# A change to a kernel

A Trainium2 kernel in raw Bass. Each change is traced through the code before it is run; then its result is given, and at the end why.

## The inputs

From the reference program:

~~~python
kernel_name = 'mk_decoder_preln_d2_seqx_r8_73dbb5'
~~~

The reference program's inputs, by name, type and shape:

~~~text
x: float32 [16, 56, 256]
ctx_2048: float32 [16, 1500, 256]
mask_BxSx4224_bf0: bool [16, 56, 528]
L0_attn_W_qkv: float32 [8192, 256]
L0_attn_W_z: float32 [4096, 256]
L0_attn_W_b: float32 [32, 256]
L0_attn_W_a: float32 [32, 256]
L0_attn_conv_w: float32 [8192, 4]
L0_attn_dt_bias: float32 [32]
L0_attn_A_log: float32 [32]
L0_attn_norm_w: float32 [128]
L0_attn_W_out: float32 [256, 4096]
L0_xattn_wq: float32 [256, 256]
L0_xattn_wk: float32 [256, 256]
L0_xattn_wv: float32 [256, 256]
L0_xattn_wo: float32 [256, 256]
L0_ffn_gate_w: float32 [8, 256]
L0_ffn_w1: float32 [8, 512, 256]
L0_ffn_w2: float32 [8, 256, 512]
L0_ffn_w3: float32 [8, 512, 256]
L1_attn_Wq: float32 [256, 256]
L1_attn_bq: float32 [256]
L1_attn_Wk: float32 [128, 256]
L1_attn_bk: float32 [128]
L1_attn_Wv: float32 [128, 256]
L1_attn_bv: float32 [128]
L1_attn_Wo: float32 [256, 256]
L1_attn_bo: float32 [256]
L1_attn_rand_matrix: float32 [8, 16]
L1_xattn_Wq: float32 [256, 2048]
L1_xattn_Wk: float32 [256, 512]
L1_xattn_Wv: float32 [256, 512]
L1_xattn_Wo: float32 [2048, 256]
L1_xattn_q_norm_w: float32 [128]
L1_xattn_k_norm_w: float32 [128]
L1_ffn_W_r: float32 [8, 256]
L1_ffn_b_r: float32 [8]
L1_ffn_W1: float32 [1024, 256]
L1_ffn_b1: float32 [1024]
L1_ffn_W2: float32 [256, 1024]
L1_ffn_b2: float32 [256]
L1_ffn_A1: float32 [8, 8, 256]
L1_ffn_B1: float32 [8, 1024, 8]
L1_ffn_A2: float32 [8, 8, 1024]
L1_ffn_B2: float32 [8, 256, 8]
~~~

## The kernel

This version passes the check below. Parts that the changes do not touch are left out, as marked.

~~~python
from collections import namedtuple
from contextlib import ExitStack
import numpy as np
import concourse.bass as bass
from concourse import mybir
F32 = mybir.dt.float32
F32R = mybir.dt.float32r
ALU = mybir.AluOpType
ACT = mybir.ActivationFunctionType
AX = mybir.AxisListType
BATCH, SEQ, HID = 16, 56, 256
PAIRS = BATCH // 2
PT = 2 * SEQ
TOK = BATCH * SEQ
HALF = TOK // 2
HPAIRS = PAIRS // 2
CC = HID // 128
BANK = 512
SPLIT_TERMS = ((0, 0), (0, 1), (1, 0))
NK, DK, NV, KC = 16, 128, 32, 4
VPK = NV // NK
GROUPS = 4
GK = NK // GROUPS
GV = GK * VPK
SYS = PAIRS * GV
UNITS = PAIRS * GV // 4
BLK = SEQ // 2
CTX, KT = 1500, 125
NKT = CTX // KT
KS = 500
NKS = CTX // KS
E0, F0 = 8, 512
ECUTS = TOK // 128
ETILES, WSLOTS, EROW = 2 * ECUTS + E0 - 1, 4, HID + 1
E1, R1, F1 = 8, 8, 1024
LSCALE = 2.0
AH, AHKV, AD = 16, 8, 16
AF = AD // 2
QKH = AH + AHKV
XH, XKV, XD = 16, 4, 128
XG = XH // XKV
SOLVE_TILES, ROUTED_TILES, PRODUCT_TILES = 30, (10, 6), 12
class Shared:
    pass
def sb(nc, ctx, name, shape, dt=F32):
    return ctx.enter_context(nc.sbuf_tensor(f"{name}_sb", list(shape), dt))
def pb(nc, ctx, name, banks):
    return ctx.enter_context(nc.psum_tensor(name, [128, banks, BANK], F32))
def sem(nc, ctx, name):
    handle = nc.alloc_semaphore(name)
    ctx.callback(nc.clear_and_free_semaphores, [handle])
    return handle
def sems(nc, ctx, tag, names, pairs="", slots=""):
    ctx.callback(nc.all_engine_barrier)
    found = [sem(nc, ctx, f"{tag}_{n}") for n in names.split()]
    found += [[sem(nc, ctx, f"{tag}_{n}{j}") for j in range(2)] for n in pairs.split()]
    found += [[sem(nc, ctx, f"{tag}_{n}{j}") for j in range(ContextValues.SLOTS)] for n in slots.split()]
    return namedtuple("Semaphores", f"{names} {pairs} {slots}")(*found)
def load_constants(nc, k, t):
    with ExitStack() as ctx:
        s = sems(nc, ctx, "init", "loaded filled")
        block = ctx.enter_context(nc.Block())
        @block.sync
        def _(sp):
            sp.dma_start(k.x[:], t["x"].rearrange("(p q) d -> q p d", q=PT)).then_inc(s.loaded, 16)
            sp.dma_start(k.ident[:], t["ident"]).then_inc(s.loaded, 16)
            sp.wait_ge(s.loaded, 32)
        @block.gpsimd
        def _(pool):
            nc.gpsimd.memset(k.ones[:], 1.0).then_inc(s.filled, 1)
            nc.gpsimd.memset(k.minus_half[:], -0.5).then_inc(s.filled, 1)
            nc.gpsimd.memset(k.half[:], 0.5).then_inc(s.filled, 1)
            nc.gpsimd.memset(k.eps6[:], 1e-6).then_inc(s.filled, 1)
            pool.wait_ge(s.filled, 4)
def store_result(nc, k, out):
    with ExitStack() as ctx:
        s = sems(nc, ctx, "end", "stored")
        block = ctx.enter_context(nc.Block())
        @block.sync
        def _(sp):
            sp.dma_start(out.rearrange("(p q) d -> q p d", q=PT), k.x[:]).then_inc(s.stored, 16)
            sp.wait_ge(s.stored, 16)
def layernorm(nc, k, tag, loads, early=(), keep=None):
    with ExitStack() as ctx:
        stats = sb(nc, ctx, f"{tag}_stats", [PT, PAIRS, 6])
        meanvar = sb(nc, ctx, f"{tag}_meanvar", [PT, PAIRS, 2])
        vareps = sb(nc, ctx, f"{tag}_vareps", [PT, PAIRS])
        rstd = sb(nc, ctx, f"{tag}_rstd", [PT, PAIRS])
        xn = keep if keep is not None else sb(nc, ctx, f"{tag}_xn", [PT, PAIRS, HID])
        ps = pb(nc, ctx, f"{tag}_ps", 4)
        s = sems(nc, ctx, tag, "loaded stats meanvar var_ready rstd_ready xn_ready turned copied")
        block = ctx.enter_context(nc.Block())
        @block.sync
        def _(sp):
            for dst, src in loads:
                sp.dma_start(dst, src).then_inc(s.loaded, 16)
            for dst, src, landed in early:
                sp.dma_start(dst, src).then_inc(landed, 16)
            sp.wait_ge(s.loaded, 16 * len(loads))
        @block.vector
        def _(dve):
            for p in range(PAIRS):
                nc.vector.bn_stats(stats[:, p, :], k.x[:, p, :]).then_inc(s.stats, 1)
            for p in range(PAIRS):
                dve.wait_ge(s.stats, p + 1)
                nc.vector.bn_aggr(meanvar[:, p, :], stats[:, p, :]).then_inc(s.meanvar, 1)
            dve.wait_ge(s.meanvar, PAIRS)
            nc.vector.tensor_scalar_add(vareps[:], meanvar[:, :, 1], 1e-5).then_inc(s.var_ready, 1)
            dve.wait_ge(s.rstd_ready, 1)
            for p in range(PAIRS):
                nc.vector.tensor_scalar(xn[:, p, :], k.x[:, p, :], meanvar[:, p, 0:1], rstd[:, p:p + 1],
                                        ALU.subtract, ALU.mult).then_inc(s.xn_ready, 1)
            for b in (1, 3):
                dve.wait_ge(s.turned, b + 1)
                nc.vector.tensor_copy(k.xnT[:, b % CC, (b // CC) * HALF:(b // CC + 1) * HALF],
                                      ps[:, b, 0:HALF]).then_inc(s.copied, 1)
        @block.gpsimd
        def _(pool):
            pool.wait_ge(s.var_ready, 1)
            nc.gpsimd.tensor_tensor(rstd[:], vareps[:], k.minus_half[0:PT, 0:PAIRS], ALU.pow)\
                .then_inc(s.rstd_ready, 1)
        @block.tensor
        def _(pe):
            for b in range(4):
                pe.wait_ge(s.xn_ready, HPAIRS * (b // CC + 1))
                for p in range(HPAIRS):
                    last = nc.tensor.transpose(ps[:, b, p * PT:(p + 1) * PT],
# ... lines 128 to 131 left out
        def _(act):
            for b in (0, 2):
                act.wait_ge(s.turned, b + 1)
                nc.scalar.copy(k.xnT[:, b % CC, (b // CC) * HALF:(b // CC + 1) * HALF],
# ... lines 136 to 139 left out
def gdn_gates(nc, k, t, gdn):
    with ExitStack() as ctx:
# ... lines 142 to 155 left out
        ps = pb(nc, ctx, "gg_ps", 1)
# ... lines 157 to 160 left out
        def _(pe):
            for p in range(PAIRS):
                for c in range(CC):
                    last = nc.tensor.matmul(psv[:, p, :], k.xnT[:, c, p * PT:(p + 1) * PT], wba[:, c, :],
# ... lines 165 to 197 left out
def gdn_project(nc, k, t, grp, s, ctx):
# ... lines 199 to 206 left out
    proj = pb(nc, ctx, "gp_proj", 4)
    psk = pb(nc, ctx, "gp_psk", 2)
    psv = pb(nc, ctx, "gp_psv", 2)
# ... lines 210 to 223 left out
    def _(pe):
        def project(h, n, q):
# ... lines 226 to 228 left out
            for c in range(CC):
                last = nc.tensor.matmul(proj[:, q % 4, 0:HALF], wt[h % 2][:, q // 2, c, :],
                                        k.xnT[:, c, (q % 2) * HALF:(q % 2 + 1) * HALF],
# ... lines 232 to 293 left out
    def _(dve):
        def convolve(h, n, tile):
            dve.wait_ge(s.evac, 8 * n + 2 * tile + 2)
            dst = conv[:, h % 2, tile, :].rearrange("c (b t) -> c b t", t=SEQ)
            for tap in range(KC - 1):
                if tap:
                    dve.wait_ge(s.conv_step, STEPS * n + 2 * tile + tap)
                done = s.conv_done if tap == KC - 2 else s.conv_step
# ... lines 302 to 304 left out
        def norms(h, n):
            dve.wait_ge(s.ssq, n + 1)
            dve.wait_ge(s.roots, 2 * n)
# ... lines 308 to 310 left out
            nc.vector.reciprocal(k.rnk2[:, h, :], nsq[:, 0, :]).then_inc(s.rnk2, 1)
# ... lines 312 to 317 left out
                                        k.kqmask[:].unsqueeze(1).broadcast_to([PT, 2, 2 * PT]),
                                        ALU.mult).then_inc(s.gm_done, 1)
        def values(h, n, tiles):
            dve.wait_ge(s.roots, 2 * n + 2)
            for q in tiles:
                dve.wait_ge(s.v_turned[h % 2], 4 * (grp * 2 + h // 2) + q + 1)
                nc.vector.tensor_tensor(k.v[:, h * VPK + q // 2, (q % 2) * HPAIRS:(q % 2 + 1) * HPAIRS, :],
                                        psv[0:PT, q % 2, :].rearrange("q (p d) -> q p d", p=HPAIRS),
                                        nk[:, (q % 2) * HPAIRS:(q % 2 + 1) * HPAIRS].unsqueeze(2)
                                        .broadcast_to([PT, HPAIRS, 128]), ALU.mult).then_inc(s.v_done, 1)
        nc.vector.memset(raw[:, :, :, 0:KC - 1], 0.0).then_inc(s.padded, 1)
        dve.wait_ge(s.padded, grp + 1)
        for new, old, n in heads():
            for part in range(4):
                if old is not None:
                    if part == 0:
                        norms(old, n - 1)
                    if part < 2:
                        mask(old, n - 1, (2 * part, 2 * part + 1))
                    else:
                        values(old, n - 1, (2 * part - 4, 2 * part - 3))
                if new is not None:
                    convolve(new, n, part)
    @block.gpsimd
    def _(pool):
        for new, old, n in heads():
            if old is not None:
                pool.wait_ge(s.nsq_ready, n)
                pool.wait_ge(s.v_done, 4 * (n - 1))
                nc.gpsimd.tensor_tensor(nk[:], nsq[:, 0, :], k.half[0:PT, 0:PAIRS], ALU.pow).then_inc(s.roots, 1)
                nc.gpsimd.tensor_tensor(k.rnq[:, old, :], nsq[:, 1, :], k.minus_half[0:PT, 0:PAIRS],
                                        ALU.pow).then_inc(s.roots, 1)
            if new is not None:
                pool.wait_ge(s.ssq, n)
                for which in range(2):
                    pool.wait_ge(s.conv_done, 4 * n + which + 1)
                    nc.gpsimd.tensor_tensor(sq[:, which, :], conv[:, new % 2, which, :], conv[:, new % 2, which, :],
                                            ALU.mult).then_inc(s.squared, 1)
class ContextValues:
    SLOTS = 3
    def __init__(self, nc, k, t, s, ctx, tag, ps, first, tiles_before):
        self.nc, self.k, self.t, self.s, self.ps = nc, k, t, s, ps
        self.first, self.first_piece, self.before = *first, tiles_before
        self.w = sb(nc, ctx, f"{tag}_wv", [128, CC, XKV * XD])
        self.raw = sb(nc, ctx, f"{tag}_vraw", [128, self.SLOTS, CC, 256])
        self.stage = sb(nc, ctx, f"{tag}_vstage", [128, 2, XKV * XD])
    def load_weights(self, sp):
        sp.dma_start(self.w[:], self.t["x_wv"]).then_inc(self.s.v_w, 16)
    def load(self, act, y):
        if y >= self.SLOTS:
            act.wait_ge(self.s.v_ps, self.before + 2 * (y - self.SLOTS + 1))
        act.dma_start(self.raw[:, y % self.SLOTS], self.t["c_pieces"][self.first_piece + y]).then_inc(self.s.v_raw[y % self.SLOTS], 16)
    def product(self, pe, x, uses_before):
        y = x // 2
        slot = y % self.SLOTS
        if x % 2 == 0:
            pe.wait_ge(self.s.v_raw[slot], uses_before * 16 + 16 * (y // self.SLOTS + 1))
        if x >= 2:
            pe.wait_ge(self.s.v_staged, self.before + x - 1)
        for c in range(CC):
            last = self.nc.tensor.matmul(self.ps[:, x % 2, :], self.raw[:, slot, c, x % 2 * KT:x % 2 * KT + 128],
                                         self.w[:, c, :], start=(c == 0), stop=(c == CC - 1))
        last.then_inc(self.s.v_ps, 1)
    def evict(self, act, x, tiles):
        act.wait_ge(self.s.v_ps, self.before + x + 1)
        if x >= 2:
            act.wait_ge(self.s.v_out[x % 2], self.before * 8 + 16 * (x // 2))
        self.nc.scalar.copy(self.stage[:, x % 2, :], self.ps[:, x % 2, :]).then_inc(self.s.v_staged, 1)
        act.wait_ge(self.s.v_staged, self.before + x + 1)
        act.dma_start(self.k.values_hbm[self.first + x], self.stage[:, x % 2, :])\
            .then_inc(self.s.v_out[x % 2], 16)
        if x % 2 and x // 2 + self.SLOTS < tiles // 2:
            self.load(act, x // 2 + self.SLOTS)
    def finish(self, eng, tiles):
        for j in range(2):
            eng.wait_ge(self.s.v_out[j], self.before * 8 + 8 * tiles)
def gdn_systems_and_solve(nc, k, t, grp, s, ctx):
    cs = sb(nc, ctx, "gs_cs", [PT, PAIRS, GV])
    wz = k.shared[:, 0:CC * 512].rearrange("c (k n) -> c k n", k=CC)
# ... lines 397 to 411 stand in the diff
        return grp * UNITS + u + 1
    def return_systems(eng, half):
        eng.wait_ge(s.t_out[half], 16 * (grp + 1))
        eng.wait_ge(s.zeroed, grp + 1)
        for b in range(2):
            r0 = half * SEQ + b * BLK
            eng.dma_start(k.tt[r0:r0 + BLK, :, r0:r0 + BLK],
                          k.scratch_t[half, b].rearrange("m r c -> r m c")).then_inc(s.t_in, 16)
    @block.sync
    def _(sp):
        made.load_weights(sp)
        sp.dma_start(wz, t["gdn_wz"][grp][:, :, 0:512]).then_inc(s.wz_in, 16)
        CHUNK = PAIRS // 4
        for part in range(4):
            for j in range(2):
                sp.wait_ge(s.apt[j], 4 * PAIRS * grp + 4 * CHUNK * (part + 1))
            m = slice(part * CHUNK * GV, (part + 1) * CHUNK * GV)
            for half in range(2):
                for b in range(2):
                    r0 = half * SEQ + b * BLK
                    sp.dma_start(k.scratch_a[half, b, m].rearrange("m r c -> r m c"),
                                 k.apt[r0:r0 + BLK, 0, m, r0:r0 + BLK]).then_inc(s.a_out, 16)
        sp.wait_ge(s.a_out, 256 * (grp + 1))
        for half in range(2):
            sp.dma_start(flat(asys[half * SYS:(half + 1) * SYS]),
                         k.scratch_a[half].rearrange("b m r c -> m b (r c)")).then_inc(s.a_in, 16)
        sp.wait_ge(s.z, upto(PAIRS - 1))
        sp.dma_start(wz, t["gdn_wz"][grp][:, :, 512:1024]).then_inc(s.wz_in, 16)
        sp.wait_ge(s.solved, (BLK - 1) * (grp + 1))
        for half in range(2):
            sp.dma_start(k.scratch_t[half].rearrange("b m r c -> m b (r c)"),
                         flat(tsys[half * SYS:(half + 1) * SYS])).then_inc(s.t_out[half], 16)
        return_systems(sp, 0)
    @block.gpsimd
    def _(pool):
        with pool.Fori(0, PAIRS) as p:
            for j in range(2):
                pool.wait_ge(s.emm[j], grp * PAIRS + p)
                nc.gpsimd.tensor_tensor(urhs[:, j], k.upto[:].unsqueeze(1).broadcast_to([PT, 4, PT]),
                                        k.logdecay[:, p, bass.ds(grp * GV + j * 4, 4)].unsqueeze(2)
                                        .broadcast_to([PT, 4, PT]), ALU.mult).then_inc(s.u_ready[j], 1)
        nc.gpsimd.memset(tsys[:], 0.0).then_inc(s.t_zero, 1)
        pool.wait_ge(s.t_zero, 2 * grp + 1)
        for j in range(2):
            pool.wait_ge(s.apt[j], 4 * PAIRS * (grp + 1))
        ones = k.ones[0:2 * SYS, 0:2 * BLK].rearrange("m (b r) -> m b r", b=2)
        nc.gpsimd.tensor_tensor(flat(tsys[:])[:, :, 0:BLK * BLK:BLK + 1], ones, ones, ALU.mult).then_inc(s.t_zero, 1)
        nc.gpsimd.memset(k.gmtt[:], 0.0).then_inc(s.zeroed, 1)
        made.finish(pool, TILES)
        pool.wait_ge(s.t_in, 64 * (grp + 1))
    @block.tensor
    def _(pe):
        for p in range(PAIRS):
            for j in range(2):
                pe.wait_ge(s.u_ready[j], grp * PAIRS + p + 1)
                pe.wait_ge(s.dec_ready[j], grp * PAIRS + p)
                nc.tensor.matmul(ps_e[0:PT, j, 0:4 * PT], k.after[:], urhs[:, j], start=True, stop=True)\
                    .then_inc(s.emm[j], 1)
            if p == 0:
                pe.wait_ge(s.v_w, 16 * grp + 16)
            made.product(pe, p, grp * (TILES // 2 // made.SLOTS))
        for q in range(2):
# ... lines 474 to 483 stand in the diff
                made.product(pe, x, grp * (TILES // 2 // made.SLOTS))
    @block.scalar
# ... lines 486 to 491 stand in the diff
                act.wait_ge(s.apt[j], 4 * (grp * PAIRS + p))
                nc.scalar.activation(dec[j][:, :, 1:], ps_e[0:PT, j, 0:4 * PT].rearrange("q (v w) -> q v w", v=4),
                                     ACT.Exp).then_inc(s.dec_ready[j], 1)
            made.evict(act, p, TILES)
        for q in range(2):
# ... lines 497 to 503 stand in the diff
    @block.vector
    def _(dve):
        nc.vector.memset(dec[0][:, :, 0:1], 1.0).then_inc(s.lead, 1)
        nc.vector.memset(dec[1][:, :, 0:1], 1.0).then_inc(s.lead, 1)
        nc.vector.tensor_tensor(cs[:].rearrange("q p (h e) -> q p h e", e=VPK),
                                k.beta[:, :, bass.ds(grp * GV, GV)].rearrange("q p (h e) -> q p h e", e=VPK),
                                k.rnk2[:].rearrange("q h p -> q p h").unsqueeze(3)
                                .broadcast_to([PT, PAIRS, GK, VPK]), ALU.mult).then_inc(s.lead, 1)
        with dve.Fori(0, PAIRS) as p:
            for j in range(2):
                dve.wait_ge(s.lead, 3 * grp + 3)
                dve.wait_ge(s.dec_ready[j], grp * PAIRS + p + 1)
                for v in range(4):
                    vh = j * 4 + v
                    nc.vector.scalar_tensor_tensor(
                        out=k.apt[:, :, bass.ds(p * GV + vh, 1), :].rearrange("q a m w -> q a (m w)"),
                        in0=overlap_view(dec[j], v, 2, PT), scalar=cs[:, p, vh:vh + 1],
# ... lines 521 to 535 stand in the diff
                .then_inc(s.solved, 1)
def gdn_output(nc, k, t, grp, s, ctx):
    rq = sb(nc, ctx, "go_rq", [PT, PAIRS, GV])
    rq2 = sb(nc, ctx, "go_rq2", [PT, PAIRS, GV])
    y = sb(nc, ctx, "go_y", [PT, 3, 512])
    d = sb(nc, ctx, "go_d", [PT, 2, 512])
    r = sb(nc, ctx, "go_r", [PT, 512])
    w = sb(nc, ctx, "go_w", [PT, 512])
    osq = sb(nc, ctx, "go_osq", [PT, 512])
    ssq = sb(nc, ctx, "go_ssq", [PT, 4])
    mean = sb(nc, ctx, "go_mean", [PT, 4])
    eps = sb(nc, ctx, "go_eps", [PT, 4])
    root = sb(nc, ctx, "go_root", [PT, 4])
    fac = sb(nc, ctx, "go_fac", [PT, 4])
    og = sb(nc, ctx, "go_og", [PT, 512])
    ogn = sb(nc, ctx, "go_ogn", [PT, 512])
    ogT = sb(nc, ctx, "go_ogT", [128, 2, 4 * PT])
    wo = sb(nc, ctx, "go_wo", [128, GV, HID])
    ps = pb(nc, ctx, "go_ps", 8)
    Y, R, W, O, T, OUT = (0, 1), (2, 3), 4, 5, 6, 7
    block = ctx.enter_context(nc.Block())
    def unit(u):
        return u // 2, u % 2, (u // 2) * GV + (u % 2) * 4
    def upto(u):
        return grp * UNITS + u + 1
    def quad(x):
        return x.rearrange("q (v n) -> q v n", v=4)
    @block.sync
    def _(sp):
        sp.dma_start(wo[:], t["gdn_wo"][grp]).then_inc(s.wo_in, 16)
        sp.dma_start(k.shared[:], t["gdn_w"][(grp + 1) * GK]).then_inc(s.w_in[0], 16)
    @block.tensor
    def _(pe):
        for i in range(UNITS + 6):
            u = i
            if u < UNITS:
                p, q, m = unit(u)
                if u >= 2:
                    pe.wait_ge(s.y_ready, upto(u - 2))
                    pe.wait_ge(s.d_ready, upto(u - 2))
                for v in range(4):
                    last = nc.tensor.matmul(ps[0:PT, Y[u % 2], v * 128:(v + 1) * 128], k.tt[:, m + v, :],
                                            k.v[:, q * 4 + v, p, :], start=True, stop=True)
                last.then_inc(s.y, 1)
            u = i - 1
            if 0 <= u < UNITS:
                p, q, m = unit(u)
                pe.wait_ge(s.y_ready, upto(u))
                if u >= 2:
                    pe.wait_ge(s.r_ready, upto(u - 2))
                for v in range(4):
                    last = nc.tensor.matmul(ps[0:PT, R[u % 2], v * 128:(v + 1) * 128], k.apt[:, 0, m + v, :],
                                            y[:, u % 3, v * 128:(v + 1) * 128], start=True, stop=True)
                last.then_inc(s.r, 1)
            u = i - 2
            if 0 <= u < UNITS:
                p, q, m = unit(u)
                pe.wait_ge(s.r_ready, upto(u))
                pe.wait_ge(s.w_ready, upto(u - 1))
                for v in range(4):
                    last = nc.tensor.matmul(ps[0:PT, W, v * 128:(v + 1) * 128], k.tt[:, m + v, :],
                                            r[:, v * 128:(v + 1) * 128], start=True, stop=True)
                last.then_inc(s.w, 1)
            u = i - 3
            if 0 <= u < UNITS:
                p, q, m = unit(u)
                pe.wait_ge(s.w_ready, upto(u))
                pe.wait_ge(s.og, upto(u - 1))
                pe.wait_ge(s.osq, upto(u - 1))
                for v in range(4):
                    last = nc.tensor.matmul(ps[0:PT, O, v * 128:(v + 1) * 128], k.apt[:, 1, m + v, :],
                                            w[:, v * 128:(v + 1) * 128], start=True, stop=True)
                last.then_inc(s.o, 1)
            u = i - 5
            if 0 <= u < UNITS:
                pe.wait_ge(s.ogn, upto(u))
                pe.wait_ge(s.ogT, upto(u - 1))
                for v in range(4):
                    last = nc.tensor.transpose(ps[:, T, v * PT:(v + 1) * PT], ogn[:, v * 128:(v + 1) * 128],
# ... lines 615 to 643 left out
            if u == 0:
                act.wait_ge(s.wo_in, 16 * grp + 16)
                nc.scalar.mul(wo[:], wo[:], k.normw[:]).then_inc(s.wo_scaled, 1)
            u = i - 5
            if 0 <= u < UNITS:
                act.wait_ge(s.turned, upto(u))
                if u >= 2:
                    act.wait_ge(s.out, upto(u - 2))
                nc.scalar.copy(ogT[:, u % 2, :], ps[:, T, 0:4 * PT]).then_inc(s.ogT, 1)
    @block.vector
    def _(dve):
        nc.vector.tensor_copy(rq[:].rearrange("q p (h e) -> q p h e", e=VPK),
                              k.rnq[:].rearrange("q h p -> q p h").unsqueeze(3)
                              .broadcast_to([PT, PAIRS, GK, VPK])).then_inc(s.rq, 1)
        dve.wait_ge(s.rq, 2 * grp + 1)
        nc.vector.scalar_tensor_tensor(out=rq2[:], in0=rq[:], scalar=1.0 / 128, in1=rq[:],
                                       op0=ALU.mult, op1=ALU.mult).then_inc(s.rq, 1)
        for i in range(UNITS + 6):
            u = i
            if u < UNITS:
                p, q, m = unit(u)
                dve.wait_ge(s.y_ready, upto(u))
                if u >= 2:
                    dve.wait_ge(s.r_ready, upto(u - 2))
                nc.vector.tensor_tensor(quad(d[:, u % 2, :]), k.v[:, q * 4:q * 4 + 4, p, :], quad(ps[0:PT, Y[u % 2], :]),
                                        ALU.subtract).then_inc(s.d_ready, 1)
            u = i - 1
            if 0 <= u < UNITS:
                dve.wait_ge(s.r, upto(u))
                dve.wait_ge(s.d_ready, upto(u))
                dve.wait_ge(s.w, upto(u - 1))
                nc.vector.tensor_tensor(r[:], ps[0:PT, R[u % 2], :], d[:, u % 2, :], ALU.add).then_inc(s.r_ready, 1)
            u = i - 2
            if 0 <= u < UNITS:
                dve.wait_ge(s.w, upto(u))
                dve.wait_ge(s.o, upto(u - 1))
                nc.vector.tensor_tensor(w[:], ps[0:PT, W, :], y[:, u % 3, :], ALU.add).then_inc(s.w_ready, 1)
            u = i - 3
            if 0 <= u < UNITS:
                dve.wait_ge(s.osq, upto(u))
                dve.wait_ge(s.mean, upto(u - 1))
                nc.vector.tensor_reduce(ssq[:], quad(osq[:]), AX.X, ALU.add).then_inc(s.ssq_o, 1)
                dve.wait_ge(s.ogn, upto(u - 1))
                nc.vector.tensor_tensor(og[:], ps[0:PT, O, :], k.gate[:, u, :], ALU.mult).then_inc(s.og, 1)
            u = i - 6
            if 0 <= u < UNITS and u % 2:
                p = u // 2
                dve.wait_ge(s.out, upto(u))
                nc.vector.tensor_tensor(k.x[:, p, :], k.x[:, p, :], ps[0:PT, OUT, 0:HID], ALU.add)\
                    .then_inc(s.added, 1)
    @block.gpsimd
    def _(pool):
        pool.wait_ge(s.rq, 2 * grp + 2)
        for i in range(UNITS + 6):
            u = i - 3
            if 0 <= u < UNITS:
                p, q, m = unit(u)
                pool.wait_ge(s.ssq_o, upto(u))
                nc.gpsimd.tensor_tensor(mean[:], ssq[:], rq2[:, p, q * 4:q * 4 + 4], ALU.mult).then_inc(s.mean, 1)
                pool.wait_ge(s.mean, upto(u))
                nc.gpsimd.tensor_tensor(eps[:], mean[:], k.eps6[0:PT, 0:4], ALU.add).then_inc(s.eps, 1)
                pool.wait_ge(s.eps, upto(u))
                nc.gpsimd.tensor_tensor(root[:], eps[:], k.minus_half[0:PT, 0:4], ALU.pow).then_inc(s.root, 1)
                pool.wait_ge(s.root, upto(u))
                nc.gpsimd.tensor_tensor(fac[:], root[:], rq[:, p, q * 4:q * 4 + 4], ALU.mult).then_inc(s.fac, 1)
                pool.wait_ge(s.fac, upto(u))
                pool.wait_ge(s.og, upto(u))
                pool.wait_ge(s.turned, upto(u - 1))
                nc.gpsimd.tensor_tensor(quad(ogn[:]), quad(og[:]), fac[:].unsqueeze(2).broadcast_to([PT, 4, 128]),
                                        ALU.mult).then_inc(s.ogn, 1)
        pool.wait_ge(s.w_in[0], 32 * grp + 48)
def gated_delta_rule(nc, k, t):
    with ExitStack() as ctx:
        k.beta = sb(nc, ctx, "beta", [PT, PAIRS, NV])
        k.logdecay = sb(nc, ctx, "logdecay", [PT, PAIRS, NV])
        k.after = sb(nc, ctx, "after", [PT, PT])
        k.upto = sb(nc, ctx, "upto", [PT, PT])
        k.kqmask = sb(nc, ctx, "kqmask", [PT, 2 * PT])
# ... lines 722 to 728 stand in the diff
        k.v = sb(nc, ctx, "values", [PT, GV, PAIRS, 128])
        k.gmtt = sb(nc, ctx, "gmtt", [PT, GK * PAIRS * 2 * PT])
        k.tt = k.gmtt[:].rearrange("q (m w) -> q m w", w=PT)
        k.apt = sb(nc, ctx, "apt", [PT, 2, SYS, PT])
        k.rnk2 = sb(nc, ctx, "rnk2", [PT, GK, PAIRS])
        k.rnq = sb(nc, ctx, "rnq", [PT, GK, PAIRS])
        k.scratch_a = nc.dram_tensor("scratch_a", [2, 2, SYS, BLK, BLK], F32, kind="Internal").ap()
        k.scratch_t = nc.dram_tensor("scratch_t", [2, 2, SYS, BLK, BLK], F32, kind="Internal").ap()
        with nc.Fori(0, GROUPS) as grp:
            with ExitStack() as inner:
                gdn_project(nc, k, t, grp, s, inner)
            with ExitStack() as both:
                k.gate = sb(nc, both, "gates", [PT, UNITS, 512])
                for part in (gdn_systems_and_solve, gdn_output):
                    with ExitStack() as inner:
                        part(nc, k, t, grp, s, inner)
def context_loads(k, t, p):
    for e in range(2):
        yield k.kvT[:, p % 2, e], t["c_ctxT"][2 * p + e][:, :, 0:CTX], k.ca.t_in[p % 2]
    for e in range(2):
        yield k.kv[:, p % 2, e], t["c_ctx"][2 * p + e], k.ca.n_in[p % 2]
def context_projections(nc, k, t):
    with ExitStack() as ctx:
        wq = sb(nc, ctx, "cp_wq", [128, CC, HID])
        wk = sb(nc, ctx, "cp_wk", [128, CC, HID])
        wv = sb(nc, ctx, "cp_wv", [128, CC, HID])
        layernorm(nc, k, "ln1", [(wq[:], t["c_wq"]), (wk[:], t["c_wk"]), (wv[:], t["c_wv"]), (k.wo[:], t["c_wo"])],
                  early=[load for p in range(2) for load in context_loads(k, t, p)])
        ps = pb(nc, ctx, "cp_ps", 8)
        s = sems(nc, ctx, "cp", "product even odd padded")
        block = ctx.enter_context(nc.Block())
        @block.gpsimd
        def _(pool):
            nc.gpsimd.memset(k.qP[:, :, :, SEQ:], 0.0).then_inc(s.padded, 1)
            pool.wait_ge(s.padded, 1)
        @block.tensor
        def _(pe):
            for n in range(16):
                if n >= 8:
                    pe.wait_ge((s.even, s.odd)[n % 2], (n - 8) // 2 + 1)
                if n < 8:
                    w, f, half = (wq, wk)[n // 4], n // 2 % 2, n % 2
                    for c in range(CC):
                        last = nc.tensor.matmul(ps[:, n, 0:HALF], w[:, c, f * 128:(f + 1) * 128],
                                                k.xnT[:, c, half * HALF:(half + 1) * HALF],
                                                start=(c == 0), stop=(c == CC - 1))
                else:
                    for e in range(2):
                        b = 2 * (n - 8) + e
                        for c in range(CC):
                            last = nc.tensor.matmul(ps[0:SEQ, n % 8, e * HID:(e + 1) * HID],
                                                    k.xnT[:, c, b * SEQ:(b + 1) * SEQ], wv[:, c, :],
                                                    start=(c == 0), stop=(c == CC - 1))
                last.then_inc(s.product, 1)
        def evacuate(eng, n, copy, scaled):
            eng.wait_ge(s.product, n + 1)
            done = (s.even, s.odd)[n % 2]
            if n < 4:
                f, half = n // 2, n % 2
                scaled(k.qP[:, f, half * PAIRS:(half + 1) * PAIRS, 0:SEQ],
                       ps[:, n, 0:HALF].rearrange("d (b n) -> d b n", n=SEQ), 1 / 16).then_inc(done, 1)
            elif n < 8:
                copy(k.knT[:, n // 2 % 2, n % 2 * HALF:(n % 2 + 1) * HALF], ps[:, n, 0:HALF]).then_inc(done, 1)
            else:
                copy(k.vnew[:, 2 * (n - 8):2 * (n - 8) + 2, :].rearrange("q b d -> q (b d)"),
                     ps[0:SEQ, n % 8, :]).then_inc(done, 1)
        @block.scalar
        def _(act):
            for n in range(0, 16, 2):
                evacuate(act, n, nc.scalar.copy, nc.scalar.mul)
        @block.vector
        def _(dve):
            for n in range(1, 16, 2):
                evacuate(dve, n, nc.vector.tensor_copy, nc.vector.tensor_scalar_mul)
def context_softmax(nc, k, t):
    KEYS = CTX + SEQ
    SPAN = KEYS // 4
    NT = NKT + 1
    QT = 4
    LATER = PAIRS - 2
    with ExitStack() as ctx:
# ... lines 810 to 816 left out
        ps_s = pb(nc, ctx, "cs_ps_s", 4)
        ps_t = pb(nc, ctx, "cs_ps_t", 2)
        ps_o = pb(nc, ctx, "cs_ps_o", 1)
        ps_x = pb(nc, ctx, "cs_ps_x", 1)
# ... lines 821 to 836 left out
        def _(pe):
            def scores(p, spans):
                if 0 in spans:
                    pe.wait_ge(k.ca.t_in[p % 2], 32 * (p // 2) + 32)
# ... lines 841 to 953 left out
def add_projection(nc, k, tag, w, srcT, chunks, bias=None):
    with ExitStack() as ctx:
        ps = pb(nc, ctx, f"{tag}_ps", 8)
# ... lines 957 to 975 left out
def context_attention(nc, k, t):
    with ExitStack() as ctx:
# ... lines 978 to 983 left out
        k.ca = sems(nc, ctx, "ca", "", pairs="t_in n_in")
        context_projections(nc, k, t)
        context_softmax(nc, k, t)
def route(nc, k, tag, norm_tag, weight, bias, experts=8, loads=(), awaited=None,
          pool_work=None, act_work=None, keep=None):
    N = PAIRS * experts
    with ExitStack() as ctx:
        w = sb(nc, ctx, f"{tag}_w", [128, CC, experts])
        earlier = sb(nc, ctx, f"{tag}_earlier", [PT, experts * experts])
# ... lines 993 to 1002 left out
        before = sb(nc, ctx, f"{tag}_before", [PT, N, experts])
        operands = [(w[:], weight), (earlier[:], k.t["earlier"])]
        if bias is not None:
            operands.append((brow[:], bias))
        layernorm(nc, k, norm_tag, operands, keep=keep)
        ps = pb(nc, ctx, f"{tag}_ps", 1)
# ... lines 1009 to 1022 left out
        def _(pe):
            for p in range(PAIRS):
                for c in range(CC):
                    last = nc.tensor.matmul(ps[0:PT, 0, p * experts:(p + 1) * experts],
                                            k.xnT[:, c, p * PT:(p + 1) * PT], w[:, c, :],
# ... lines 1028 to 1073 left out
def routed_experts(nc, k, t, s, plan):
# ... lines 1075 to 1077 left out
    FT = F0 // 128
    W13 = CC * F0
    with ExitStack() as ctx:
# ... lines 1081 to 1084 left out
        before = sb(nc, ctx, "es_before", [128, E0, E0])
# ... lines 1086 to 1099 left out
        gate = sb(nc, ctx, "et_gate", [128, 2, FT * 128])
# ... lines 1101 to 1104 left out
        up = pb(nc, ctx, "et_up", 4)
        pt = pb(nc, ctx, "et_pt", 2)
        down = pb(nc, ctx, "et_down", 2)
# ... lines 1108 to 1186 left out
        def _(act):
# ... lines 1188 to 1191 left out
            for n in range(ETILES + 1):
                i = n
                if i < ETILES:
# ... lines 1195 to 1197 left out
                    nc.scalar.activation(gate[:, i % 2, :], up[:, i % 2 * 2, :], ACT.Silu).then_inc(s.gated, 1)
# ... lines 1199 to 1208 left out
        def _(dve):
# ... lines 1210 to 1262 left out
            for n in range(ETILES + 1):
# ... lines 1264 to 1272 left out
                if 0 <= i < ETILES:
# ... lines 1274 to 1277 left out
                    nc.vector.tensor_tensor(flat(hid[:, i % 2]), gate[:, i % 2, :], up[:, i % 2 * 2 + 1, :],
# ... lines 1279 to 1314 left out
def routed_swiglu(nc, k, t):
    with ExitStack() as ctx:
# ... lines 1317 to 1322 left out
        plan = sb(nc, ctx, "rs_plan", [128, t["s_plan"].shape[1]])
# ... lines 1324 to 1330 left out
        ids = plan[0:PT, t["s_plan"].shape[1] - 2 * PAIRS:].rearrange("q (m p) -> q m p", m=2)
# ... lines 1332 to 1340 left out
def feature_products(nc, k, t):
# ... lines 1342 to 1347 left out
    with ExitStack() as ctx:
# ... lines 1349 to 1368 left out
        ps = pb(nc, ctx, "fp_ps", 8)
# ... lines 1370 to 1380 left out
        def _(pe):
            for p in range(PAIRS):
                for c in range(CC):
                    last = nc.tensor.matmul(ps[0:PT, p, :], k.xnT[:, c, p * PT:(p + 1) * PT], w[:, c, :],
# ... lines 1385 to 1427 left out
        def _(dve):
# ... lines 1429 to 1455 left out
            for p in range(PAIRS):
                dve.wait_ge(s.feat, p + 1)
                prod = ps[0:PT, 4 + p % 4, 0:QKH * AF].rearrange("q (h f) -> q h f", f=AF)
                at = arg[:, p * QKH:(p + 1) * QKH, :]
                nc.vector.tensor_copy(at[:, :, 0:AF], prod).then_inc(s.argued, 1)
                nc.vector.tensor_scalar_add(at[:, :, AF:], prod, float(np.pi / 2)).then_inc(s.argued, 1)
# ... lines 1462 to 1469 left out
def feature_mix(nc, k, t):
    QN, KN = AH * AD, AHKV * AD
    with ExitStack() as ctx:
        prod = sb(nc, ctx, "fm_prod", [PT, 2, AH, AHKV, AD])
# ... lines 1474 to 1477 left out
        ps = pb(nc, ctx, "fm_ps", 4)
        ps_v = pb(nc, ctx, "fm_psv", 2)
# ... lines 1480 to 1482 left out
        s = sems(nc, ctx, "fm", "prod scored prod2 mixed out back turned copied")
        block = ctx.enter_context(nc.Block())
        @block.gpsimd
        def _(pool):
            for p in range(PAIRS):
# ... lines 1488 to 1490 left out
                nc.gpsimd.tensor_tensor(prod[:, p % 2], feat[:, 0:AH, :].unsqueeze(2)
                                        .broadcast_to([PT, AH, AHKV, AD]),
                                        feat[:, AH:, :].unsqueeze(1).broadcast_to([PT, AH, AHKV, AD]),
                                        ALU.mult).then_inc(s.prod, 1)
        @block.vector
        def _(dve):
            for p in range(PAIRS):
                dve.wait_ge(s.prod, p + 1)
                nc.vector.tensor_reduce(score[:, p % 2], prod[:, p % 2], AX.X, ALU.add).then_inc(s.scored, 1)
# ... lines 1500 to 1559 left out
def grouped_queries(nc, k, t, pre):
    QUADS = PAIRS * XKV
    with ExitStack() as ctx:
# ... lines 1563 to 1573 left out
        ps = pb(nc, ctx, "gq_ps", 4)
        pt = pb(nc, ctx, "gq_pt", 2)
# ... lines 1576 to 1591 left out
        def _(pe):
            for u in range(QUADS + 2):
                if u < QUADS:
# ... lines 1595 to 1597 left out
                    for c in range(CC):
                        last = nc.tensor.matmul(ps[0:PT, u % 4, :], k.xnT[:, c, p * PT:(p + 1) * PT],
# ... lines 1600 to 1664 left out
def grouped_softmax(nc, k, t, pre):
# ... lines 1666 to 1672 left out
    with ExitStack() as ctx:
# ... lines 1674 to 1691 left out
        ps_s = pb(nc, ctx, "gx_ps_s", 3)
        ps_t = pb(nc, ctx, "gx_ps_t", 2)
        ps_k = pb(nc, ctx, "gx_ps_k", 2)
        ps_o = pb(nc, ctx, "gx_ps_o", 1)
# ... lines 1696 to 1703 left out
        def plan(first, last):
            tasks, n = [], 0
            def turn(kind, e, x):
                nonlocal n
                tasks.append((kind, e, x, n % 2, n // 2))
# ... lines 1709 to 1713 left out
            for e in range(2 * HP):
# ... lines 1715 to 1720 left out
                tasks.append(("scores", e, 0, None, None))
# ... lines 1722 to 1724 left out
                tasks.append(("exp", e, 0, None, None))
                for tile in made:
                    tasks.append(("scale_keys", e, tile, None, None))
                for tile in made:
                    if tile % QT == QT - 1 and not (last and tile // QT > 0):
                        tasks.append(("split", e, tile // QT, None, None))
                if e % 2 and (e > 1 or not first):
                    tasks.append(("late_values", e - 3, 0, 0, copies))
                if old:
                    turn("turn_probs", e - 1, ROUNDS - 1)
                tasks.append(("norm", e, 0, None, None))
                if h % 2 and not (last and j == 1 and h == HP - 1):
                    tasks.append(("low_keys", e, (h // 2 + 1) % XKV, None, None))
                if h == 0 and not (last and j == 1):
                    tasks.append(("halve_queries", e, 0, None, None))
                if e % 2 == 0 and old:
                    tasks.append(("early_values", e - 2, 0, (n - 1) % 2, so_far()))
                for x in range(max(len(made), len(tiles))):
                    if x < len(tiles):
                        tasks.append(("make_keys", e, tiles[x], None, None))
                        tasks.append(("square_keys", e, tiles[x], None, None))
                    if x < len(made):
                        turn("turn_keys", e, made[x])
                for tile in tiles:
                    tasks.append(("sum_keys", e, tile, None, None))
                if h % 2 == 0 and not (last and j == 1 and h == HP - 2):
                    tasks.append(("high_keys", e, (h // 2 + 1) % XKV, None, so_far()))
                if e == 1 and not first:
                    tasks.append(("project", -1, 0, None, None))
# ... lines 1754 to 2039 left out
def lora_slots(nc, k, a1):
    ER = E1 * R1
    with ExitStack() as ctx:
        chosen = sb(nc, ctx, "ls_chosen", [PT, 2, PAIRS, E1])
        z = sb(nc, ctx, "ls_z", [PT, 2, PAIRS, 128])
        ps = pb(nc, ctx, "ls_ps", 1)
        pt = pb(nc, ctx, "ls_pt", 4)
        s = sems(nc, ctx, "ls", "product onehot chosen weight scaled zeroed masked turned copied low summed")
# ... lines 2048 to 2050 left out
        def _(pool):
            nc.gpsimd.memset(z[:], 0.0).then_inc(s.zeroed, 1)
        @block.tensor
        def _(pe):
            for p in range(PAIRS):
                for c in range(CC):
                    last = nc.tensor.matmul(psv[:, p, :], k.xnT[:, c, p * PT:(p + 1) * PT], a1[:, c, :],
# ... lines 2058 to 2073 left out
        def _(dve):
# ... lines 2075 to 2084 left out
            dve.wait_ge(s.zeroed, 1)
# ... lines 2086 to 2099 left out
def lora_mlp(nc, k, w1s, b1xs, b1, w2a2, b2x, b2):
    FT = F1 // 128
    ER = E1 * R1
    with ExitStack() as ctx:
# ... lines 2104 to 2107 left out
        up = pb(nc, ctx, "lm_up", 4)
        down = pb(nc, ctx, "lm_down", 2)
        pt = pb(nc, ctx, "lm_pt", 2)
        s = sems(nc, ctx, "lm", "upped differed based changed first_gelued gelued downed weighed parted zeroed summed turned copied last added")
# ... lines 2112 to 2114 left out
        both = sb(nc, ctx, "lm_both", [128, 2, HALF])
        @block.gpsimd
        def _(pool):
            nc.gpsimd.memset(z2[:], 0.0).then_inc(s.zeroed, 1)
# ... lines 2119 to 2177 left out
        def _(dve):
# ... lines 2179 to 2192 left out
            dve.wait_ge(s.zeroed, 1)
# ... lines 2194 to 2214 left out
def routed_lora(nc, k, t):
    with ExitStack() as ctx:
# ... lines 2217 to 2225 left out
        ER, FT = E1 * R1, F1 // 128
# ... lines 2227 to 2238 left out
        to_split = ((k.xs, k.xnT), (w1s, w1), (b1xs, b1x))
# ... lines 2240 to 2254 left out
def decoder(nc, t, out, stages=range(6)):
    with ExitStack() as ctx:
        k = Shared()
        k.x = sb(nc, ctx, "x", [PT, PAIRS, HID])
        k.xnT = sb(nc, ctx, "xnT", [128, CC, TOK])
# ... lines 2260 to 2271 left out
def lay_out(**inputs):
    a = {n: np.asarray(v) for n, v in inputs.items()}
    f = np.ascontiguousarray
    def chunked(w):
        return f(w.T.reshape(-1, 128, w.shape[0]).transpose(1, 0, 2))
# ... lines 2277 to 2283 left out
    for h in range(NK):
# ... lines 2285 to 2287 left out
        per_head.append(np.concatenate([mats.reshape(128, -1), taps.reshape(128, -1)], axis=1))
# ... lines 2289 to 2315 left out
    after = np.zeros((128, 128))
# ... lines 2317 to 2356 left out
def kernel(**inputs):
    import concourse.bacc as _bacc
    from concourse.bass_utils import run_bass_kernel_spmd as _run
    arrays = lay_out(**inputs)
    nc = _bacc.Bacc("TRN2", target_bir_lowering=False, num_devices=1)
    t = {n: nc.dram_tensor(n, v.shape, mybir.dt.from_np(v.dtype), kind="ExternalInput").ap()
# ... lines 2363 to 2367 left out
~~~

## The check

Each version is built for the chip and then run in the instruction-level simulator with its race detector on. The run must end, and the outputs must be finite and agree with the reference within bounds. A version can fail by a data race, a semaphore race, a deadlock, NaN or inf, wrong values, a read of memory that it has not written, or a refusal by the build. The simulator fills memory that was never written with NaN and refuses most reads of bytes that still belong to an earlier tile.

## Change 1, to the kernel above

~~~diff
--- before.py
+++ after.py
@@ -397,15 +397,15 @@
     asys = sb(nc, ctx, "gv_asys", [2 * SYS, 2, BLK, BLK])
     tsys = sb(nc, ctx, "gv_tsys", [2 * SYS, 2, BLK, BLK])
     prod = sb(nc, ctx, "gv_prod", [2 * SYS, 2, BLK, BLK])
-    ps_e = pb(nc, ctx, "gs_ps", 2)
-    ps = pb(nc, ctx, "gv_ps", 4)
+    ps_e = pb(nc, ctx, "gs_ps", 4)
+    aturn = ps_e[:].rearrange("q k n -> q (k n)")[:, 0:2 * BLK * BLK].rearrange("q (b c j) -> q b c j", b=2, c=BLK)
+    ps = pb(nc, ctx, "gv_ps", 2)
     ps_v = pb(nc, ctx, "gv_psv", 2)
     made = ContextValues(nc, k, t, s, ctx, "gv", ps_v, (grp * SOLVE_TILES, grp * (SOLVE_TILES // 2)), grp * SOLVE_TILES)
     block = ctx.enter_context(nc.Block())
     flat = lambda x: x.rearrange("m b r c -> m b (r c)")
     urhs = asys[0:PT].rearrange("q b r c -> q (b r c)")[:, 0:8 * PT].rearrange("q (j v w) -> q j v w", j=2, v=4)
-    dec = [prod[0:PT].rearrange("q b r c -> q (b r c)")[:, j * 4 * (PT + 1):(j + 1) * 4 * (PT + 1)]
-           .rearrange("q (v w) -> q v w", v=4) for j in range(2)]
+    dec = [ps_e[0:PT, 2 + j, 0:4 * (PT + 1)].rearrange("q (v w) -> q v w", v=4) for j in range(2)]
     TILES = SOLVE_TILES
     FILLS = range(PAIRS, 2 * PAIRS), range(2 * PAIRS, TILES)
     def upto(u):
@@ -474,10 +474,10 @@
             pe.wait_ge(s.wz_in, 32 * grp + 16 * (q + 1))
             for p in range(PAIRS):
                 u = q * PAIRS + p
-                if u >= 4:
-                    pe.wait_ge(s.silu, upto(u - 4))
+                if u >= 2:
+                    pe.wait_ge(s.silu, upto(u - 2))
                 for c in range(CC):
-                    last = nc.tensor.matmul(ps[0:PT, u % 4, :], k.xnT[:, c, p * PT:(p + 1) * PT], wz[:, c, :],
+                    last = nc.tensor.matmul(ps[0:PT, u % 2, :], k.xnT[:, c, p * PT:(p + 1) * PT], wz[:, c, :],
                                             start=(c == 0), stop=(c == CC - 1))
                 last.then_inc(s.z, 1)
             for x in FILLS[q]:
@@ -486,6 +486,7 @@
     def _(act):
         for y in range(made.SLOTS):
             made.load(act, y)
+        act.wait_ge(s.lead, 3 * grp + 2)
         for p in range(PAIRS):
             for j in range(2):
                 act.wait_ge(s.emm[j], grp * PAIRS + p + 1)
@@ -497,7 +498,7 @@
             for p in range(PAIRS):
                 u = q * PAIRS + p
                 act.wait_ge(s.z, upto(u))
-                nc.scalar.activation(k.gate[:, 2 * p + q, :], ps[0:PT, u % 4, :], ACT.Silu).then_inc(s.silu, 1)
+                nc.scalar.activation(k.gate[:, 2 * p + q, :], ps[0:PT, u % 2, :], ACT.Silu).then_inc(s.silu, 1)
             for x in FILLS[q]:
                 made.evict(act, x, TILES)
         return_systems(act, 1)
@@ -521,15 +522,17 @@
                         in1=k.gmtt[:, bass.ds((vh // VPK) * PAIRS * 2 * PT + p * 2 * PT, 2 * PT)]
                         .rearrange("q (a w) -> q a w", a=2),
                         op0=ALU.mult, op1=ALU.mult).then_inc(s.apt[j], 1)
-        dve.wait_ge(s.a_in, 32 * (grp + 1))
-        dve.wait_ge(s.t_zero, 2 * grp + 2)
         for j in range(2):
             dve.wait_ge(s.apt[j], 4 * PAIRS * (grp + 1))
+        dve.wait_ge(s.a_in, 32 * (grp + 1))
+        nc.vector.tensor_copy(aturn, asys[:].rearrange("m b j c -> m b c j")).then_inc(s.a_turned, 1)
+        dve.wait_ge(s.t_zero, 2 * grp + 2)
+        dve.wait_ge(s.a_turned, grp + 1)
         for c in range(1, BLK):
             if c > 1:
                 dve.wait_ge(s.solved, (BLK - 1) * grp + c - 1)
             nc.vector.tensor_tensor(prod[:, :, 0:c, 0:c], tsys[:, :, 0:c, 0:c],
-                                    asys[:, :, 0:c, c].unsqueeze(2).broadcast_to([2 * SYS, 2, c, c]),
+                                    aturn[:, :, c, 0:c].unsqueeze(2).broadcast_to([2 * SYS, 2, c, c]),
                                     ALU.mult).then_inc(s.prod, 1)
             dve.wait_ge(s.prod, (BLK - 1) * grp + c)
             nc.vector.tensor_reduce(tsys[:, :, 0:c, c], prod[:, :, 0:c, 0:c], AX.X, ALU.add)\
@@ -722,7 +725,7 @@
         k.normw = sb(nc, ctx, "normw", [128, 1])
         k.shared = sb(nc, ctx, "shared", [128, 4 * CC * 128 + 4 * KC])
         s = sems(nc, ctx, "gdn", "evac projected squared v_done ssq gm_done kq_done conv_done nsq_ready "
-                 "conv_step padded roots rnk2 lead a_out a_in solved t_in t_zero zeroed prod "
+                 "conv_step padded roots rnk2 lead a_out a_in a_turned solved t_in t_zero zeroed prod "
                  "wz_in wo_in v_w v_ps v_staged silu z y_ready d_ready y r r_ready w w_ready o og osq ogn ogT turned out added "
                  "wo_scaled ssq_o mean eps root fac rq", pairs="w_in v_turned emm u_ready dec_ready apt v_out t_out", slots="v_raw")
         gdn_gates(nc, k, t, s)
~~~

### Trace

1. The hunks in order.
 - Allocation: `ps_e` grows from 2 to 4 banks and `ps` shrinks from 4 to 2. `aturn` is a new view over the banks of `ps_e`. `dec[j]` moves from `prod` (SBUF) to bank 2+j of `ps_e`.
 - PE: the gate product uses `ps[.., u % 2]` and waits on `silu` for u-2.
 - ACT, first: new `act.wait_ge(s.lead, 3 * grp + 2)` before the `dec` loop.
 - ACT, second: Silu reads `ps[.., u % 2]`.
 - DVE: the `apt` waits move up. A `tensor_copy` of transposed `asys` into `aturn` increments `a_turned`. The solve multiplies by `aturn[:, :, c, 0:c]`.
 - Semaphores: `a_turned` is added to the names.

2. PSUM space. The banks are 4 (`ps_e`) + 2 (`ps`) + 2 (`ps_v`) = 8, which is all eight. The old total was 2+4+2 = 8. If banks are handed out in order, `ps_e` holds 0-3, `ps` 4-5 and `ps_v` 6-7. SBUF tensors do not change size.

3. Bounds of the new views.
 - `dec[j]`: 4·(112+1) = 452 floats, inside one 512-float bank.
 - `aturn`: 2·28·28 = 1568 of 2048 floats, reaching 32 floats into bank 3. SYS = 8·8 = 64, so `asys` has 2·SYS = 128 partitions, the same as `ps_e`.
 - The copy has a partition dim plus (b, c, j) on both sides. Output strides are 784, 28, 1 and input strides are 784, 1, 28. That is three free dims within a 4-D pattern.

4. Legality of operands.
 - The memset of `dec[j][:, :, 0:1]` is a Vector fp32 write to PSUM. The Exp writes fp32 PSUM from ACT. The PSUM page of the Trainium skill allows both engines 4-byte writes.
 - `scalar_tensor_tensor` now reads `in0` from PSUM, with `in1=k.gmtt` and `cs` in SBUF.
 - The solve multiply reads `tsys` in SBUF and `aturn` in PSUM. Each has one PSUM tensor input, and that page says a second one would read as zeros, so the limit is kept.
 - GpSimd touches `urhs`, `tsys`, `k.gmtt` and inputs, all in SBUF. It never touched `dec`, and no DMA reads `dec` or `aturn`.

5. Can an instruction of the Vector engine cross banks? The one-bank limit is stated for a matmul output. The advanced-details page of the Trainium skill says a single instruction may read several PSUM banks. For a write over several banks it states no restriction, and addresses along the partition are contiguous (8 × 2 KiB). The layout supports the copy, but the write case stays a small residue of doubt about the build.

6. Does `overlap_view` accept the new `dec`? Its body is left out. Its argument was already a sliced, rearranged view with an offset for j=1 and dims [112, 4, 113], and it has the same dims now. A two-window view for v=3 starts at 339; windows of 112 shifted by one end at 339+112 = 451, the last written element. The printed lines show no mismatch.

7. Who writes `dec` before the DVE reads it? Column 0 comes from the two memsets (`lead` 1 and 2 of the group). Columns 1: come from the Exp, with `dec_ready[j]`. The DVE waits for `lead` >= 3·grp+3 and `dec_ready[j]` >= grp·8+p+1. At grp=0, p=0 these are 3 and 1; at grp=3, p=7 they are 12 and 32. Every element is written.

8. Could ACT and DVE meet in bank 2 or 3?
 - Start: the memsets write banks 2 and 3. ACT now waits for `lead` >= 3·grp+2, reached only when the second memset has finished, since both sit on the DVE's strict FIFO. The third increment, `cs`, touches SBUF only. The value entering group grp is 3·grp, so no earlier increment meets the wait.
 - p=0 to p=1: ACT waits for `apt[j]` >= 4·(grp·8+1), which is four finished reads of `dec[j]` for p=0. At p=7 it needs 4·(grp·8+7).
 - While the DVE reads `dec[0]` in bank 2, ACT may write `dec[1]` in bank 3, a different bank. Closed by the `apt[j]` wait.

9. Could PE disturb `dec`? The E matmul writes bank j (0 or 1) only, 448 columns. Its start flag clears bits in that bank and no data elsewhere. PE waits for `dec_ready[j]` >= grp·8+p before rewriting, so ACT has finished reading. ACT reads bank j and writes bank 2+j, with no other engine in either.

10. Does `aturn` overwrite live data or collide? It covers banks 0-3. The DVE waits for both `apt[j]` >= 32·(grp+1), so all 64 reads of `dec` for the group have finished. Each of those followed `dec_ready[j]`, so the Exps finished reading banks 0-1, and those in turn followed `emm`. After that, PE and ACT in this block address only `ps` and `ps_v`. No conflict remains.

11. Is `asys` complete at the copy? `s.a_in` gets two DMAs of 16 per group, and the wait is 32·(grp+1), the full count. The two DMAs cover partitions 0-63 and 64-127, every b, r and c. `scratch_a` is filled by 4·2·2 = 16 DMAs, awaited as 256·(grp+1). `urhs` aliases `asys`, but the `apt` chain before `a_out` puts its matmul reads earlier. The copy also reads elements the old solve skipped; all come from `k.apt`, written whole by the DVE loop.

12. Is the transposition right? `aturn[m,b,c,j] = asys[m,b,j,c]`. The old operand `asys[:, :, 0:c, c]` over j equals `aturn[:, :, c, 0:c]`. For c=1 both give element (0,1); for c=14, rows 0..13 of column 14; for c=27, rows 0..26 of column 27. `unsqueeze(2)` gives [128,2,1,c], broadcast over rows as before. The values are identical fp32.

13. Same-engine read after write: the Vector page warns that the pipeline flush does not make it safe. `dve.wait_ge(s.a_turned, grp + 1)` follows the copy, and one increment per group gives 1..4. The semaphore is in the list before use. `prod` is no longer aliased by `dec`; its multiply writes exactly the square the reduce reads after its `prod` wait.

14. Two-slot gate ring. PE at u=2 waits for `silu` >= grp·16+1, the Silu of u=0; at u=8 for grp·16+7, unit 6; at u=15 for grp·16+14, unit 13. ACT reads the same `u % 2`. Silu u needs only z u, so the tighter ring forms no loop. Between q=0 and q=1, PE runs products 8..15, needing evicts that ACT issues after Silu 7, which needs z 7, already issued. SP reloads `wz` after z 7, and PE waits for it at 32·grp+32. PE's earlier products in the p loop need evicts that follow Exps, unchanged. ACT's new `lead` wait depends on two memsets that wait for nothing. No deadlock.

15. Block edges. The first memset hits banks that `proj` used in `gdn_project`. `convolve` waits on `evac` before that block's DVE work ends, so those products were evacuated. The last `aturn` read, at c=27, precedes the `prod` wait and the final `solved`, which SP awaits before the block ends; `gdn_output` then reuses banks 0-3 after it. How a Block closes is not printed, but the banks have been quiet by then.

16. Weighing. No fault was found. The riskiest new access is the four-bank `tensor_copy` into `aturn` over the banks of `dec` and the E products, closed by `dve.wait_ge(s.apt[j], 4 * PAIRS * (grp + 1))`. Next is the memset against the Exp in one bank, closed by `act.wait_ge(s.lead, 3 * grp + 2)`. The forecast is a pass, with a little doubt left on the bank-crossing write and the unseen `overlap_view`.

Verdict before the run: it passes the check (chance of passing: 88 in 100).

### Result

The version passed the check. It also gave the right result on a Trainium2 chip.

## Why change 1 passed

A near version failed with a data race:

~~~text
PsumBankConflict: PSUM bank conflict (core 0): Activation WRITE(gs_ps) and the earlier DVE WRITE(gs_ps) both use PSUM bank 2, partitions 0-31, and nothing orders them: the earlier instruction is DVE instruction #123 and engine Activation is only synchronized with DVE instructions through #122.
Prior Instruction I-2593 : DVE Memset out=[dt.float32@gs_ps_set+1024:[[2048, 112], [113, 4]]] mode=Const constant=1065353216  update:S[gdn_lead]++1
[cut]
~~~

From that version to this one:

~~~diff
--- before.py
+++ after.py
@@ -41,18 +41,7 @@
 XG = XH // XKV
 SOLVE_TILES, ROUTED_TILES, PRODUCT_TILES = 30, (10, 6), 12
-_use=0
-_peak=[]
-def _drop(b):
-    global _use
-    _use-=b
 class Shared:
     pass
 def sb(nc, ctx, name, shape, dt=F32):
-    import numpy as _n
-    global _use,_peak
-    b=int(_n.prod(shape[1:]))*4
-    _use+=b
-    ctx.callback(_drop,b)
-    _peak.append((_use,name))
     return ctx.enter_context(nc.sbuf_tensor(f"{name}_sb", list(shape), dt))
 def pb(nc, ctx, name, banks):
@@ -498,4 +487,5 @@
         for y in range(made.SLOTS):
             made.load(act, y)
+        act.wait_ge(s.lead, 3 * grp + 2)
         for p in range(PAIRS):
             for j in range(2):
~~~

The easiest place to break is the start of the group's `dec` loop. `dec[j]` now lies in bank 2+j of `ps_e`. The DVE memsets `dec[0][:, :, 0:1]` while ACT writes `dec[0][:, :, 1:]`: disjoint bytes, but one bank and the same partitions. For p=0 the older ACT waits order nothing here: `s.emm[j]` comes from PE, and `act.wait_ge(s.apt[j], 4 * (grp * PAIRS + p))` asks only for the previous groups' counts.

The near version lacked `act.wait_ge(s.lead, 3 * grp + 2)`. Its message names exactly this pair, an Activation write and the DVE Memset at `gs_ps_set+1024` with pattern `[113, 4]` in bank 2. ACT was synchronized only through #122, and the memset is #123. With the wait, ACT's first Exp starts after both memsets. The PSUM page gives the rule: order two engines by bank × quadrant, not by address. The message applies it.

While `dec` was in `prod` (SBUF), the two writes had separate bytes and no bank, so no such wait was needed.

Later reuse is closed by the `apt` counts. Both reach 32·(grp+1) before the copy into `aturn`, and `dve.wait_ge(s.a_turned, grp + 1)` orders the first read after that copy.

The trace in hindsight. The forecast was right. Step 8 decided it: it put the memsets and the Exp in one bank and closed the pair with the `lead` wait, the pair that the near version's message names.

Step 14 is false in "products 8..15, needing evicts that ACT issues after Silu 7". Products 8 and 9 need `v_staged` +7 and +9−1 = +8, met by evicts 6 and 7 in the earlier p loop; only 10..15 need evicts after Silu 7. The finding of no deadlock stands.

Step 6 rested on the unprinted `overlap_view`, and step 15 on the unprinted Block closing. The build and the correct chip result settle the doubts about the copy across four banks and about `overlap_view`.

To carry over. When a buffer moves from SBUF to PSUM, recheck every pair of engines that touches it by bank and quadrant. Writes by two engines to disjoint columns of one bank and quadrant, such as a memset lead column beside an activation's output, then need an order between them, such as a semaphore wait.
